# A change to a kernel

A Trainium2 kernel in Tile for eight cores. Each change is traced through the code before it is run; then its result is given, and at the end why.

## The inputs

From the reference program:

~~~python
kernel_name = 'mk_xattn_ffn_d1_seqx_r4_cd7249'
~~~

The reference program's inputs, by name, type and shape, before any split over the cores:

~~~text
x: bfloat16 [64, 128, 256]
ctx_1024: bfloat16 [64, 128, 256]
L0_xattn_Wq: bfloat16 [256, 256]
L0_xattn_bq: bfloat16 [256]
L0_xattn_Wk: bfloat16 [256, 256]
L0_xattn_bk: bfloat16 [256]
L0_xattn_Wv: bfloat16 [256, 256]
L0_xattn_bv: bfloat16 [256]
L0_xattn_Wo: bfloat16 [256, 256]
L0_xattn_bo: bfloat16 [256]
L0_ffn_kernel_router_DE: bfloat16 [256, 8]
L0_ffn_kernel_gating_EDF: bfloat16 [8, 256, 512]
L0_ffn_kernel_up_EDF: bfloat16 [8, 256, 512]
L0_ffn_kernel_down_EFD: bfloat16 [8, 512, 256]
~~~

## The kernel

This version passes the check below.

~~~python
import concourse.tile as tile
import concourse.bass as bass
from concourse import mybir
from concourse.libnrt import PhysicalAddress, logical_to_physical_core_id, get_dma_mask_from_physical
from concourse.masks import make_identity
BF = mybir.dt.bfloat16
F32 = mybir.dt.float32
I32 = mybir.dt.int32
U32 = mybir.dt.uint32
AF = mybir.ActivationFunctionType
ALU = mybir.AluOpType
AX = mybir.AxisListType
ET = mybir.EngineType
NH = 2
T = 4
TOK = T * 128
NE = 8
ND = (2 * TOK - NE) // 128
NB = NE + ND
WC = 3072
NWD = 5
NC = 2
XW = 129
BIG = 1 << 20
def input_shard_spec():
    s = (("core_a", "core_b", "hbm"), None, None)
    return {"x": s, "ctx_1024": s}
def kernel(tc, ins, outs):
    nc = tc.nc
    out = outs[0]
    ov = out.rearrange("(r b) s d -> s r b d", r=8)
    ovr = out.rearrange("(r b) s d -> r b s d", r=8)
    groups = [list(range(8))]
    with (
        tc.sbuf_pool(name="cst", bufs=1) as cst,
        tc.tile_pool(name="dr", bufs=1, space=bass.MemoryType.DRAM) as dr,
        tc.sbuf_pool(name="wk", bufs=2) as wk,
        tc.psum_pool(name="pss", bufs=4) as pss,
        tc.psum_pool(name="psm", bufs=4) as psm,
    ):
        rcv = [nc.dram_tensor(f"rcv{h}", [8, T // NC, 128, 256], BF, kind="Internal") for h in range(NH * NC)]
        res = [cst.tile([128, T, 256], BF, name=f"res{h}") for h in range(NH)]
        with tc.collective(replica_groups=groups, shared_outs=[r[:] for r in rcv], sems=NH * NC) as cc:
            build(tc, nc, ins, ov, ovr, cst, dr, wk, pss, psm, rcv, res, cc)
def build(tc, nc, ins, ov, ovr, cst, dr, wk, pss, psm, rcv, res, cc):
    V, S, G, P, SP = nc.vector, nc.scalar, nc.gpsimd, nc.tensor, nc.sync
    pid = SP.partition_id()
    S.preload_act_table_set("natural_log_exp_and_others")
    x_sb, c_sb = [], []
    for h in range(NH):
        xt = cst.tile([128, T, 256], BF, name=f"x{h}")
        ct = cst.tile([128, T, 256], BF, name=f"c{h}")
        x_sb.append(xt)
        c_sb.append(ct)
    def load_xc(h):
        SP.dma_start(out=x_sb[h][:], in_=ins["x"][h * T:(h + 1) * T].rearrange("b s d -> s b d"))
        S.dma_start(out=c_sb[h][:], in_=ins["ctx_1024"][h * T:(h + 1) * T].rearrange("b s d -> s b d"))
    load_xc(0)
    Wq = cst.tile([128, 2, 256], BF, name="Wq")
    Wk = cst.tile([128, 2, 256], BF, name="Wk")
    Wv = cst.tile([128, 2, 256], BF, name="Wv")
    WoX = cst.tile([128, 2, 264], BF, name="WoX")
    for t_, n_ in ((Wq, "L0_xattn_Wq"), (Wk, "L0_xattn_Wk"), (Wv, "L0_xattn_Wv")):
        SP.dma_start(out=t_[:], in_=ins[n_].rearrange("(k p) n -> p k n", p=128))
    brow = cst.tile([8, 128], BF, name="brow")
    for i, n_ in enumerate(("bq", "bk", "bo")):
        S.dma_start(out=brow[2 * i:2 * i + 2, :], in_=ins["L0_xattn_" + n_].rearrange("(m p) -> m p", p=128))
    bvb = cst.tile([128, 256], BF, name="bvb")
    bob_ = cst.tile([128, 256], BF, name="bob_")
    S.dma_start(out=bob_[:], in_=ins["L0_xattn_bo"][:].partition_broadcast(128))
    S.dma_start(out=bvb[:], in_=ins["L0_xattn_bv"][:].partition_broadcast(128))
    SP.dma_start(out=WoX[:, :, 0:256], in_=ins["L0_xattn_Wo"].rearrange("(k p) n -> p k n", p=128))
    Wr = cst.tile([128, 2, 8], BF, name="Wr")
    S.dma_start(out=Wr[:], in_=ins["L0_ffn_kernel_router_DE"].rearrange("(k p) n -> p k n", p=128))
    for h in range(1, NH):
        load_xc(h)
    NROW = NE * TOK
    xg_d = [nc.dram_tensor(f"xgd{h}", [NROW, XW], I32, kind="Internal") for h in range(NH)]
    y_d = [nc.dram_tensor(f"yd{h}", [2 * TOK, 256], BF, kind="Internal") for h in range(NH)]
    zt = cst.tile([128, XW], I32, name="zt")
    G.memset(zt[:], 0)
    def zfill(h):
        for q in range(0, NROW, 1024):
            a = min(1024, NROW - q) // 128
            SP.dma_start(out=xg_d[h][q:q + a * 128, :].rearrange("(p a) c -> p a c", a=a), in_=zt[:].unsqueeze(1).to_broadcast([128, a, XW]))
    zfill(0)
    We = cst.tile([128, NE, WC], BF, name="We")
    for e in range(NE):
        for o, n_, k in ((0, "kernel_gating_EDF", 2), (1024, "kernel_up_EDF", 2), (2048, "kernel_down_EFD", 4)):
            SP.dma_start(
                out=We[:, e, o:o + 1024].rearrange("p (k n) -> p k n", k=k),
                in_=ins["L0_ffn_" + n_][e].rearrange("(k p) n -> p k n", p=128),
            )
    zfill(1)
    ident = cst.tile([128, 128], BF, name="ident")
    make_identity(nc, ident[:])
    ones = cst.tile([128, 128], BF, name="ones")
    V.memset(ones[:], 1.0)
    tri = cst.tile([128, 128], BF, name="tri")
    G.affine_select(out=tri[:], in_=ones[:], pattern=[[1, 128]], compare_op=ALU.is_gt, fill=0.0, base=0, channel_multiplier=-1)
    def iota_f(name, shape, pattern, base, cm):
        ti = cst.tile(shape, I32, name=name + "_i")
        G.iota(ti[:], pattern=pattern, base=base, channel_multiplier=cm)
        tf = cst.tile(shape, F32, name=name)
        conv.append((tf, ti))
        return tf
    mhalf = cst.tile([128, T], F32, name="mhalf")
    G.memset(mhalf[:], -0.5)
    epsc = cst.tile([128, 1], F32, name="epsc")
    V.memset(epsc[:], 1e-5)
    def scatter(key, **kw):
        i = G.indirect_dma_start(**kw)
        tc.declare_no_dep(i.ins, group=key, reason="the index lists of these scatters are disjoint")
        tc.add_to_no_dep_group(key, i.ins)
        return i
    xr, Vaug = [], []
    for h in range(NH):
        t_ = cst.tile([128, T, 2, XW], I32, name=f"xr{h}")
        G.iota(t_[:, :, :, 128], pattern=[[256, T], [1, 2]], base=0, channel_multiplier=2)
        xr.append(t_)
        va = cst.tile([128, T, 16, 17], BF, name=f"va{h}")
        G.memset(va[:, :, :, 16:17], 1.0)
        Vaug.append(va)
    x2L = [cst.tile([128, T, 264], F32, name=f"x2L{h}") for h in range(NH)]
    mv2 = [cst.tile([128, T, 2], F32, name=f"mvb{h}") for h in range(NH)]
    xb = [cst.tile([128, T, 264], F32, name=f"xb{h}") for h in range(NH)]
    rs2 = [cst.tile([128, T], F32, name=f"rsb{h}") for h in range(NH)]
    wts = [cst.tile([128, T, 2], F32, name=f"wts{h}") for h in range(NH)]
    recs = [cst.tile([128, T, 16], F32, name=f"recs{h}") for h in range(NH)]
    QKV = [None] * NH
    Wc = cst.tile([128, 2, 2, 8], BF, name="Wc")
    MLO = cst.tile([128, 2, 8], BF, name="MLO")
    ebr = cst.tile([128, 8], BF, name="ebr")
    V.memset(ebr[:], 0.0)
    Ms = [cst.tile([128, T, 8], BF, name=f"Ms{h}") for h in range(NH)]
    tops = [cst.tile([128, T, 8], F32, name=f"top{h}") for h in range(NH)]
    idxs = [cst.tile([128, T, 2], I32, name=f"idx{h}") for h in range(NH)]
    ohs = [cst.tile([128, T, 2, 8], F32, name=f"oh{h}") for h in range(NH)]
    late = {(NH - 1, t): cst.tile([128, 16, 16], BF, name=f"ob{t}") for t in range(T - 2, T)}
    def setup_late():
        for tf, ti in conv:
            V.tensor_copy(tf[:], ti[:])
        yield
        sp_ = psm.tile([128, 16], F32, name="mm")
        for k in range(2):
            P.matmul(sp_[:, 0:8], lhsT=ones[:], rhs=Wr[:, k, :], start=(k == 0), stop=(k == 1))
        wc = cst.tile([128, 2, 8], F32, name="wc")
        V.scalar_tensor_tensor(out=wc[:], in0=sp_[:, 0:8].unsqueeze(1).to_broadcast([128, 2, 8]), scalar=-1.0 / 256, in1=Wr[:], op0=ALU.mult, op1=ALU.add)
        V.tensor_copy(Wc[:, 0, :, :], wc[:])
        V.tensor_tensor(out=Wc[:, 1, :, :], in0=wc[:], in1=Wc[:, 0, :, :], op=ALU.subtract)
        bob = cst.tile([128, 2, 128], BF, name="bob")
        for k in range(2):
            V.tensor_scalar(out=bob[:, k, :], in0=ones[:], scalar1=bcol[:, 4 + k:5 + k], scalar2=None, op0=ALU.mult)
        yield
        wot = psm.tile([128, 2, 256], BF, name="mm")
        for kd in range(2):
            for m in range(2):
                P.transpose(wot[:, kd, m * 128:(m + 1) * 128], WoX[:, m, kd * 128:(kd + 1) * 128], ident[:])
        WoT = cst.tile([128, 2, 256], BF, name="WoT")
        V.tensor_copy(WoT[:], wot[:])
        sp2 = psm.tile([128, 16], F32, name="mm")
        for i in range(4):
            P.matmul(sp2[:, 0:8], lhsT=bob[:, i % 2, :], rhs=Wc[:, i // 2, i % 2, :], start=(i == 0), stop=(i == 3))
        for h in range(NH):
            V.tensor_copy(xb[h][:, :, 256:264], sp2[:, 0:8].unsqueeze(1).to_broadcast([128, T, 8]))
        yield
        mps = psm.tile([128, 2, 8], F32, name="mm")
        for m in range(2):
            for i in range(4):
                P.matmul(mps[:, m, :], lhsT=WoT[:, i % 2, m * 128:(m + 1) * 128], rhs=Wc[:, i // 2, i % 2, :], start=(i == 0), stop=(i == 3))
        V.tensor_copy(WoX[:, :, 256:264], mps[:])
        V.tensor_tensor(out=MLO[:], in0=mps[:], in1=WoX[:, :, 256:264], op=ALU.subtract)
        V.tensor_copy(ebr[0:1, :], iota8[0:1, 0, :])
        V.tensor_scalar(out=ebr[0:1, :], in0=ebr[0:1, :], scalar1=float(TOK), scalar2=None, op0=ALU.mult)
        yield
    def rstd(o, var):
        G.tensor_scalar(out=o, in0=var, scalar1=1e-5, scalar2=None, op0=ALU.add)
        G.tensor_tensor(out=o, in0=o, in1=mhalf[:, 0:o.shape[1]], op=ALU.pow)
    bcol = cst.tile([128, 6], F32, name="bcol")
    modd = cst.tile([128, 1], F32, name="modd")
    meven = cst.tile([128, 1], F32, name="meven")
    pi = cst.tile([128, 1], I32, name="pi")
    G.iota(pi[:], pattern=[[0, 1]], base=0, channel_multiplier=1)
    conv = []
    iota8 = iota_f("iota8", [128, 1, 8], [[0, 1], [1, 8]], 0, 0)
    jrow = iota_f("jrow", [128, ND], [[1, ND]], 0, 0)
    b128 = iota_f("b128", [128, 1, T - 1], [[0, 1], [128, T - 1]], 128, 0)
    pcol = iota_f("pcol", [128, 1], [[0, 1]], 0, 1)
    def masks():
        par = cst.tile([128, 1], I32, name="par")
        V.tensor_scalar(out=par[:], in0=pi[:], scalar1=4, scalar2=1, op0=ALU.logical_shift_right, op1=ALU.bitwise_and)
        V.tensor_copy(modd[:], par[:])
        V.tensor_scalar(out=meven[:], in0=modd[:], scalar1=-1.0, scalar2=1.0, op0=ALU.mult, op1=ALU.add)
    def bias_cols():
        bps = psm.tile([128, 8], BF, name="mm")
        P.transpose(bps[:, 0:6], brow[0:6, :], ident[0:6, 0:6])
        V.tensor_copy(bcol[:], bps[:, 0:6])
    def prep(h):
        st = wk.tile([128, T, 6], F32, name="st")
        mv = wk.tile([128, T, 2], F32, name="mv")
        rs = wk.tile([128, T], F32, name="rs")
        nm = wk.tile([128, T], F32, name="nm")
        xn = wk.tile([128, T, 256], BF, name="xn", bufs=1)
        def tp(src, name, eng):
            ps = psm.tile([128, 2, TOK], BF, name="mm")
            for t in range(T):
                for k in range(2):
                    P.transpose(ps[:, k, t * 128:(t + 1) * 128], src[:, t, k * 128:(k + 1) * 128], ident[:])
            o = wk.tile([128, 2, TOK], BF, name=name)
            if eng is S:
                S.copy(o[:], ps[:])
            else:
                V.tensor_copy(o[:], ps[:])
            return o
        for t in range(T):
            V.bn_stats(out=st[:, t, :], in_=x_sb[h][:, t, :])
        for t in range(T):
            V.bn_aggr(out=mv[:, t, :], in_=st[:, t, :])
        S.activation(rs[:], mv[:, :, 1], AF.Ln, bias=epsc[:])
        S.activation(rs[:], rs[:], AF.Exp, scale=-0.5)
        cT = tp(c_sb[h], "cT", S)
        yield
        if h == 0:
            masks()
        V.scalar_tensor_tensor(out=nm[:], in0=mv[:, :, 0], scalar=-1.0, in1=rs[:], op0=ALU.mult, op1=ALU.mult)
        for t in range(T):
            V.tensor_scalar(out=xn[:, t, :], in0=x_sb[h][:, t, :], scalar1=rs[:, t:t + 1], scalar2=nm[:, t:t + 1], op0=ALU.mult, op1=ALU.add)
        if h == 0:
            bias_cols()
        yield
        KT = wk.tile([128, 2, TOK], BF, name="KT")
        def kproj(m):
            ps = psm.tile([128, TOK], F32, name="mm")
            for k in range(2):
                P.matmul(ps[:], lhsT=Wk[:, k, m * 128:(m + 1) * 128], rhs=cT[:, k, :], start=(k == 0), stop=(k == 1))
            S.activation(KT[:, m, :], ps[:], AF.Identity, bias=bcol[:, 2 + m:3 + m])
        xnT = tp(xn, "xnT", V)
        kproj(0)
        yield
        kproj(1)
        Qm = wk.tile([128, 2, T, 2, 128], BF, name="Qm")
        for m in range(2):
            ps = psm.tile([128, TOK], F32, name="mm")
            for k in range(2):
                P.matmul(ps[:], lhsT=Wq[:, k, m * 128:(m + 1) * 128], rhs=xnT[:, k, :], start=(k == 0), stop=(k == 1))
            qt = wk.tile([128, T, 128], BF, name="qt")
            S.activation(qt[:].rearrange("p t q -> p (t q)"), ps[:], AF.Identity, bias=bcol[:, m:m + 1])
            V.tensor_scalar(out=Qm[:, m, :, 0, :], in0=qt[:], scalar1=meven[:], scalar2=None, op0=ALU.mult)
            (G if h else V).tensor_scalar(out=Qm[:, m, :, 1, :], in0=qt[:], scalar1=modd[:], scalar2=None, op0=ALU.mult)
            if m == 1:
                QKV[h] = [KT, Qm, None]
            yield
        va = Vaug[h]
        for t in range(0, T, 2):
            ps = psm.tile([128, 2, 256], F32, name="mm")
            for u in range(2):
                for k in range(2):
                    P.matmul(ps[:, u, :], lhsT=cT[:, k, (t + u) * 128:(t + u + 1) * 128], rhs=Wv[:, k, :], start=(k == 0), stop=(k == 1))
            for u in range(2):
                V.tensor_tensor(out=va[:, t + u, :, 0:16], in0=ps[:, u, :].rearrange("p (a b) -> p a b", b=16), in1=bvb[:].rearrange("p (a b) -> p a b", b=16), op=ALU.add)
            yield
        for t in range(T):
            G.tensor_tensor(out=xb[h][:, t, 0:256], in0=x_sb[h][:, t, :], in1=bob_[:], op=ALU.add)
        QKV[h][2] = tp(x_sb[h], "xT", S)
        yield
    def scores_fast(h, t, g, E_):
        KT, Qm, xT = QKV[h]
        s_ps = pss.tile([128, 512], F32, name="sc")
        for m in range(2):
            P.matmul(
                s_ps[:, m * 256:(m + 1) * 256], lhsT=KT[32 * g:32 * g + 32, m, t * 128:(t + 1) * 128],
                rhs=Qm[32 * g:32 * g + 32, m, t, :, :], start=True, stop=True, tile_position=(32 * g, 0),
            )
        S.activation(E_[:, g].rearrange("p a b c -> p (a b c)"), s_ps[:], AF.Exp, scale=0.25)
    def scores_max(h, t):
        KT, Qm, xT = QKV[h]
        E_ = wk.tile([128, 4, 2, 2, 128], BF, name="E_")
        for g in range(4):
            s_ps = pss.tile([128, 512], F32, name="sc")
            for m in range(2):
                for pr in range(2):
                    P.matmul(
                        s_ps[:, (2 * m + pr) * 128:(2 * m + pr + 1) * 128], lhsT=Qm[32 * g:32 * g + 32, m, t, pr, :],
                        rhs=KT[32 * g:32 * g + 32, m, t * 128:(t + 1) * 128], start=True, stop=True, tile_position=(32 * g, 0),
                    )
            mx = wk.tile([128, 4], F32, name="mx")
            V.tensor_reduce(out=mx[:], in_=s_ps[:].rearrange("p (a b) -> p a b", b=128), axis=AX.X, op=ALU.max)
            V.tensor_scalar(out=mx[:], in0=mx[:], scalar1=-0.25, scalar2=None, op0=ALU.mult)
            Eq = wk.tile([128, 4, 128], BF, name="Eq")
            for i in range(4):
                S.activation(Eq[:, i, :], s_ps[:, i * 128:(i + 1) * 128], AF.Exp, scale=0.25, bias=mx[:, i:i + 1])
            et = psm.tile([128, 4, 128], BF, name="mm")
            for i in range(4):
                P.transpose(et[:, i, :], Eq[:, i, :], ident[:])
            V.tensor_copy(E_[:, g].rearrange("p a b c -> p (a b c)"), et[:].rearrange("p a b -> p (a b)"))
        return E_
    def newE():
        return wk.tile([128, 4, 2, 2, 128], BF, name="E_")
    r0 = [None]
    def pull():
        if r0[0] is not None:
            run(r0[0], 2)
    def av(h, t, E_):
        va = Vaug[h]
        o_ps = psm.tile([128, 16, 17], F32, name="mm")
        for hd in range(16):
            m, g, pr = hd // 8, (hd % 8) // 2, hd % 2
            P.matmul(o_ps[:, hd, :], lhsT=E_[:, g, m, pr, :], rhs=va[:, t, hd, :], start=True, stop=True)
        rec = recs[h][:, t, :]
        V.reciprocal(rec, o_ps[:, :, 16])
        pull()
        ob = late[h, t] if (h, t) in late else wk.tile([128, 16, 16], BF, name="ob")
        V.tensor_tensor(out=ob[:], in0=o_ps[:, :, 0:16], in1=rec.unsqueeze(2).to_broadcast([128, 16, 16]), op=ALU.mult)
        pull()
        return ob
    def ot(ob):
        ops = psm.tile([128, 2, 128], BF, name="mm")
        for k in range(2):
            P.transpose(ops[:, k, :], ob[:, 8 * k:8 * k + 8, :].rearrange("p a b -> p (a b)"), ident[:])
        oT = wk.tile([128, 2, 128], BF, name="oT")
        S.copy(oT[:], ops[:])
        pull()
        return oT
    def x2(h, t, oT):
        xT = QKV[h][2]
        x2p = psm.tile([128, 264], F32, name="mm")
        for k in range(2):
            P.matmul(x2p[:], lhsT=oT[:, k, :], rhs=WoX[:, k, :], start=(k == 0), stop=False)
        for k in range(2):
            P.matmul(x2p[:, 256:264], lhsT=oT[:, k, :], rhs=MLO[:, k, :], start=False, stop=False)
        for i in range(4):
            P.matmul(x2p[:, 256:264], lhsT=xT[:, i % 2, t * 128:(t + 1) * 128], rhs=Wc[:, i // 2, i % 2, :], start=False, stop=(i == 3))
        V.tensor_tensor(out=x2L[h][:, t, :], in0=x2p[:], in1=xb[h][:, t, :], op=ALU.add)
        pull()
        st2 = wk.tile([128, 6], F32, name="st2")
        V.max(out=tops[h][:, t, :], in_=x2L[h][:, t, 256:264])
        V.bn_stats(out=st2[:], in_=x2L[h][:, t, 0:256])
        pull()
        ix = wk.tile([128, 8], U32, name="ix")
        V.max_index(out=ix[:], in_max=tops[h][:, t, :], in_values=x2L[h][:, t, 256:264])
        V.bn_aggr(out=mv2[h][:, t, :], in_=st2[:])
        pull()
        ixf = wk.tile([128, 2, 1], F32, name="ixf")
        V.tensor_copy(ixf[:, :, 0], ix[:, 0:2])
        return ixf
    def rs_act(h, t):
        S.activation(rs2[h][:, t:t + 1], mv2[h][:, t, 1:2], AF.Ln, bias=epsc[:])
        S.activation(rs2[h][:, t:t + 1], rs2[h][:, t:t + 1], AF.Exp, scale=-0.5)
    def onehot(h, t, ixf):
        V.tensor_tensor(out=ohs[h][:, t], in0=iota8[:].to_broadcast([128, 2, 8]), in1=ixf[:].to_broadcast([128, 2, 8]), op=ALU.is_equal)
    def onesum(h, t):
        V.tensor_tensor(out=Ms[h][:, t, :], in0=ohs[h][:, t, 0, :], in1=ohs[h][:, t, 1, :], op=ALU.add)
    def route(h, t, oT):
        onehot(h, t, x2(h, t, oT))
        onesum(h, t)
    def ranks(h, t):
        rp = psm.tile([128, 8], F32, name="mm")
        P.matmul(rp[:], lhsT=ones[:], rhs=ebr[:], start=True, stop=False)
        for j in range(t):
            P.matmul(rp[:], lhsT=ones[:], rhs=Ms[h][:, j, :], start=False, stop=False)
        P.matmul(rp[:], lhsT=tri[:], rhs=Ms[h][:, t, :], start=False, stop=True)
        return rp
    def slots(h, t):
        rp = ranks(h, t)
        A = wk.tile([128, 2, 8], F32, name="A")
        V.tensor_tensor(out=A[:], in0=ohs[h][:, t], in1=rp[:].unsqueeze(1).to_broadcast([128, 2, 8]), op=ALU.mult)
        pull()
        with nc.allow_low_precision(reason="one nonzero integer term per row"):
            V.tensor_reduce(out=idxs[h][:, t, :], in_=A[:], axis=AX.X, op=ALU.add)
        pull()
    def scat(h, t):
        for k in range(2):
            scatter(
                f"sx{h}", out=xg_d[h][:], out_offset=bass.IndirectOffsetOnAxis(ap=idxs[h][:, t, k:k + 1], axis=0),
                in_=xr[h][:, t, k, :], in_offset=None, bounds_check=NROW - 1, oob_is_err=False,
            )
    def ln2(h, t):
        nm2 = wk.tile([128, 1], F32, name="nm2")
        V.scalar_tensor_tensor(out=nm2[:], in0=mv2[h][:, t, 0:1], scalar=-1.0, in1=rs2[h][:, t:t + 1], op0=ALU.mult, op1=ALU.mult)
        pull()
        xrb = xr[h][:].bitcast(BF)
        V.tensor_scalar(out=xrb[:, t, 0, 0:256], in0=x2L[h][:, t, 0:256], scalar1=rs2[h][:, t:t + 1], scalar2=nm2[:], op0=ALU.mult, op1=ALU.add)
        pull()
        G.tensor_copy(xr[h][:, t, 1, 0:128], xr[h][:, t, 0, 0:128])
    def attention_max(h):
        for t in range(T):
            ob = av(h, t, scores_max(h, t))
            if (h, t) in late:
                continue
            route(h, t, ot(ob))
            rs_act(h, t)
            ln2(h, t)
            slots(h, t)
            if h == 0:
                scat(h, t)
    def run(gen, n=1 << 20):
        for _ in range(n):
            if next(gen, run) is run:
                return
    oks = cst.tile([128, NH], F32, name="oks")
    def guard(h):
        ok = wk.tile([128, T * 16], F32, name="ok")
        rv_ = recs[h][:].rearrange("p t a -> p (t a)")
        V.tensor_scalar(out=ok[:], in0=rv_, scalar1=1e-30, scalar2=None, op0=ALU.is_ge)
        V.scalar_tensor_tensor(out=ok[:], in0=rv_, scalar=1e30, in1=ok[:], op0=ALU.is_le, op1=ALU.mult)
        V.tensor_reduce(out=oks[:, h:h + 1], in_=ok[:], axis=AX.X, op=ALU.add)
    def verdict():
        okb = wk.tile([128, 1], BF, name="okb")
        V.tensor_tensor(out=okb[:], in0=oks[:, 0:1], in1=oks[:, 1:2], op=ALU.add)
        fp = psm.tile([128, 1], F32, name="mm")
        P.matmul(fp[:], lhsT=ones[:], rhs=okb[:], start=True, stop=True)
        bad = cst.tile([128, 1], I32, name="bad")
        V.tensor_scalar(out=bad[:], in0=fp[:], scalar1=128.0 * T * 16 * NH - 0.5, scalar2=None, op0=ALU.is_lt)
        return bad
    def b3(ap, n):
        return ap.unsqueeze(2).to_broadcast([128, T, n])
    blk = [None] * NH
    keep = {}
    def kt(shape, dt, name):
        if name not in keep:
            keep[name] = cst.tile(shape, dt, name=name)
        return keep[name]
    def blocktab(h):
        f = lambda n, sh=(128, T, 8), d=F32: wk.tile(list(sh), d, name=n)
        cp = psm.tile([128, 8], F32, name="mm")
        for t in range(T):
            P.matmul(cp[:], lhsT=ones[:], rhs=Ms[h][:, t, :], start=(t == 0), stop=(t == T - 1))
        n = f("n", (128, 8))
        V.tensor_copy(n[:], cp[:])
        yield
        nb4 = f("nb4", (128, 8, T - 1))
        V.tensor_tensor(out=nb4[:], in0=n[:].unsqueeze(2).to_broadcast([128, 8, T - 1]), in1=b128[:].to_broadcast([128, 8, T - 1]), op=ALU.is_gt)
        yield
        nb = f("nb", (128, 8))
        V.tensor_reduce(out=nb[:], in_=nb4[:], axis=AX.X, op=ALU.add)
        yield
        C = f("C", (128, 1, 8))
        V.tensor_tensor_scan(out=C[:, 0, :], data0=nb[:], data1=nb[:], initial=0.0, op0=ALU.add, op1=ALU.bypass)
        yield
        val = kt([128, NB], I32, f"val{h}")
        V.tensor_scalar(out=val[:, 0:NE], in0=n[:], scalar1=pcol[:], scalar2=None, op0=ALU.is_gt)
        yield
        des = kt([128, NB], I32, f"des{h}")
        G.memset(des[:], BIG)
        sh = (128, ND, 8)
        le = f("le", sh)
        bj = lambda ap: ap.unsqueeze(2).to_broadcast(list(sh))
        V.tensor_tensor(out=le[:], in0=C[:].to_broadcast(list(sh)), in1=bj(jrow[:]), op=ALU.is_le)
        yield
        ej = f("ej", (128, ND))
        V.tensor_reduce(out=ej[:], in_=le[:], axis=AX.X, op=ALU.add)
        yield
        le2 = f("le2", sh)
        V.tensor_tensor(out=le2[:], in0=le[:], in1=nb[:].unsqueeze(1).to_broadcast(list(sh)), op=ALU.mult)
        yield
        cx = f("cx", (128, ND))
        V.tensor_reduce(out=cx[:], in_=le2[:], axis=AX.X, op=ALU.add)
        yield
        bjv = f("bjv", (128, ND))
        V.scalar_tensor_tensor(out=bjv[:], in0=jrow[:], scalar=1.0, in1=cx[:], op0=ALU.add, op1=ALU.subtract)
        yield
        V.tensor_scalar(out=bjv[:], in0=bjv[:], scalar1=128.0, scalar2=None, op0=ALU.mult)
        yield
        tab = kt([128, 2, ND], I32, f"tab{h}")
        V.tensor_scalar(out=tab[:, 1, :], in0=ej[:], scalar1=7.0, scalar2=None, op0=ALU.min)
        yield
        rowf = f("rowf", (128, ND))
        V.scalar_tensor_tensor(out=rowf[:], in0=ej[:], scalar=float(TOK), in1=bjv[:], op0=ALU.mult, op1=ALU.add)
        yield
        V.tensor_scalar(out=tab[:, 0, :], in0=rowf[:], scalar1=float(NROW - 128), scalar2=None, op0=ALU.min)
        yield
        V.tensor_tensor(out=le[:], in0=iota8[:].to_broadcast(list(sh)), in1=bj(ej[:]), op=ALU.is_equal)
        yield
        V.tensor_tensor(out=le[:], in0=le[:], in1=n[:].unsqueeze(1).to_broadcast(list(sh)), op=ALU.mult)
        yield
        nj = f("nj", (128, ND))
        V.tensor_reduce(out=nj[:], in_=le[:], axis=AX.X, op=ALU.add)
        yield
        V.tensor_tensor(out=nj[:], in0=nj[:], in1=bjv[:], op=ALU.subtract)
        yield
        V.tensor_scalar(out=val[:, NE:NB], in0=nj[:], scalar1=pcol[:], scalar2=None, op0=ALU.is_gt)
        yield
        blk[h] = (tab, val, des)
    def weights(h):
        f = lambda n, sh=(128, T, 8), d=F32: wk.tile(list(sh), d, name=n)
        top = tops[h]
        ex, den = f("ex"), f("den")
        V.tensor_tensor(out=ex[:], in0=top[:], in1=b3(top[:, :, 0], 8), op=ALU.subtract)
        V.tensor_tensor(out=ex[:], in0=ex[:], in1=b3(rs2[h][:], 8), op=ALU.mult)
        S.activation(ex[:], ex[:], AF.Tanh, scale=0.5)
        V.tensor_scalar(out=den[:], in0=ex[:], scalar1=-1.0, scalar2=1.0, op0=ALU.mult, op1=ALU.add)
        V.reciprocal(den[:], den[:])
        V.scalar_tensor_tensor(out=ex[:], in0=ex[:], scalar=1.0, in1=den[:], op0=ALU.add, op1=ALU.mult)
        sm = f("sm", (128, T))
        V.tensor_reduce(out=sm[:], in_=ex[:], axis=AX.X, op=ALU.add)
        V.reciprocal(sm[:], sm[:])
        d = f("d", (128, T))
        V.tensor_tensor(out=d[:], in0=ex[:, :, 0], in1=ex[:, :, 1], op=ALU.subtract)
        V.tensor_tensor(out=d[:], in0=d[:], in1=sm[:], op=ALU.mult)
        S.activation(d[:], d[:], AF.Tanh, scale=0.5)
        for k in range(2):
            V.tensor_scalar(out=wts[h][:, :, k], in0=d[:], scalar1=0.5 - k, scalar2=0.5, op0=ALU.mult, op1=ALU.add)
    xsl, wdl = [[], []], [[], []]
    wds = []
    def fetch_x(h):
        xv = xg_d[h][:].rearrange("(e r) c -> r e c", r=TOK)
        for q in range(0, NE, 4):
            if ("xs", h, q) not in keep:
                keep["xs", h, q] = wk.tile([128, 4, XW], I32, name="xs", bufs=4)
            SP.dma_start(out=keep["xs", h, q][:], in_=xv[0:128, q:q + 4, :])
    def load_x(h):
        for q in range(0, NE, 4):
            xg = keep["xs", h, q]
            for i in range(4):
                xsl[h].append(xg[:, i, :])
    def load_des(h):
        tab, val, des = blk[h]
        for q in range(0, NE, 4):
            V.copy_predicated(des[:, q:q + 4], val[:, q:q + 4], keep["xs", h, q][:, :, 128])
    def load_w(h, lo, hi):
        tab, val, des = blk[h]
        for i in range(lo, hi):
            er = nc.values_load(tab[0:1, 1, i:i + 1], engines=(ET.SP,), min_val=0, max_val=7, skip_runtime_bounds_check_because="clamped to the last expert")
            rr = nc.values_load(tab[0:1, 0, i:i + 1], engines=(ET.SP,), min_val=0, max_val=NROW - 128, skip_runtime_bounds_check_because="clamped to the last block")
            if ("w", h, i) not in keep:
                keep["w", h, i] = (wk.tile([128, XW], I32, name="xg", bufs=8), wk.tile([128, 1, WC], BF, name="wd", bufs=NWD))
            xg, wd = keep["w", h, i]
            SP.dma_start(out=xg[:], in_=xg_d[h][bass.ds(rr, 128), :])
            SP.dma_start(out=wd[:], in_=We[:, bass.ds(er, 1), :])
    def load_d(h, lo, hi):
        tab, val, des = blk[h]
        for i in range(lo, hi):
            xg, wd = keep["w", h, i]
            V.copy_predicated(des[:, NE + i:NE + i + 1], val[:, NE + i:NE + i + 1], xg[:, 128:129])
            xsl[h].append(xg[:])
            wdl[h].append(wd[:, 0, :])
    def trans(xg):
        xb_ = xg.bitcast(BF)
        tp_ = psm.tile([128, 2, 128], BF, name="mm")
        for k in range(2):
            P.transpose(tp_[:, k, :], xb_[:, k * 128:(k + 1) * 128], ident[:])
        xgT = wk.tile([128, 2, 128], BF, name="xgT", bufs=4)
        V.tensor_copy(xgT[:], tp_[:])
        return xgT
    def up_gate(xgT, w):
        gp = pss.tile([128, 512], F32, name="sc")
        up = pss.tile([128, 512], F32, name="sc")
        for ps, o in ((gp, 0), (up, 1024)):
            for m in range(4):
                for k in range(2):
                    P.matmul(ps[:, m * 128:(m + 1) * 128], lhsT=w[:, o + k * 512 + m * 128:o + k * 512 + m * 128 + 128], rhs=xgT[:, k, :], start=(k == 0), stop=(k == 1))
        sl = wk.tile([128, 512], BF, name="sl", bufs=3)
        S.activation(sl[:], gp[:], AF.Silu)
        hT = wk.tile([128, 4, 128], BF, name="hT", bufs=3)
        V.tensor_tensor(out=hT[:].rearrange("p a b -> p (a b)"), in0=up[:], in1=sl[:], op=ALU.mult)
        return hT
    def down(h, j, hT, w):
        yp = psm.tile([128, 256], F32, name="mm")
        for k in range(4):
            P.matmul(yp[:], lhsT=hT[:, k, :], rhs=w[:, 2048 + k * 256:2048 + (k + 1) * 256], start=(k == 0), stop=(k == 3))
        ys = wk.tile([128, 256], BF, name="ys", bufs=4)
        S.copy(ys[:], yp[:])
        scatter(
            f"sy{h}", out=y_d[h][:], out_offset=bass.IndirectOffsetOnAxis(ap=blk[h][2][:, j:j + 1], axis=0),
            in_=ys[:], in_offset=None, bounds_check=2 * TOK - 1, oob_is_err=False,
        )
    def weight(h, j):
        return We[:, j, :] if j < NE else wdl[h][j - NE]
    def moe(jobs, after=None):
        jobs = list(jobs)
        tq = [trans(xsl[h][j]) for h, j in jobs[:2]]
        prev = None
        for i, (h, j) in enumerate(jobs):
            w = weight(h, j)
            cur = (h, j, up_gate(tq.pop(0), w), w)
            if i + 2 < len(jobs):
                h2, j2 = jobs[i + 2]
                tq.append(trans(xsl[h2][j2]))
            if prev is not None:
                down(*prev)
            if after and i - 1 in after:
                after[i - 1]()
            prev = cur
            yield
        down(*prev)
        yield
    def gather_y(h):
        yv = y_d[h][:].rearrange("(t p k) d -> p t (k d)", p=128, k=2)
        yc = wk.tile([128, T, 2, 256], BF, name="yc", bufs=1)
        for c in range(NC):
            t0, t1 = c * T // NC, (c + 1) * T // NC
            SP.dma_start(out=yc[:, t0:t1].rearrange("p t k d -> p t (k d)"), in_=yv[:, t0:t1])
        keep["yc"] = yc
    def combine(h, t):
        yc = keep["yc"]
        tmp = wk.tile([128, 256], F32, name="tmp")
        V.scalar_tensor_tensor(out=tmp[:], in0=yc[:, t, 0, :], scalar=wts[h][:, t, 0:1], in1=x2L[h][:, t, 0:256], op0=ALU.mult, op1=ALU.add)
        V.scalar_tensor_tensor(out=res[h][:, t, :], in0=yc[:, t, 1, :], scalar=wts[h][:, t, 1:2], in1=tmp[:], op0=ALU.mult, op1=ALU.add)
    def send(h, c):
        t0, t1 = c * T // NC, (c + 1) * T // NC
        i = h * NC + c
        for arm in tc.SwitchCoreId([ET.Pool]):
            me = arm.logical % 8
            here = int(arm) % 128
            if me == 0:
                cc.wait_entry_barrier(synchronizes=[rcv[i][:]])
            else:
                dst = logical_to_physical_core_id(arm.logical - me, arm.node_id_4)
                pa = PhysicalAddress.from_phys(dst, node_id=arm.node_id_4)
                cc.remote_dma(rcv[i][me].rearrange("b s d -> s b d"), res[h][:, t0:t1, :], remote_sem=cc.sems[i], pid=pa.pnc, routing_id=pa.rid, dma_engine_mask=get_dma_mask_from_physical(here, dst))
        SP.dma_start(out=ov[:, 0, h * T + t0:h * T + t1, :], in_=res[h][:, t0:t1, :])
    def receive(h):
        for c in range(NC):
            t0, t1 = c * T // NC, (c + 1) * T // NC
            i = h * NC + c
            for arm in tc.SwitchCoreId([ET.Pool]):
                here = int(arm) % 128
                if arm.logical % 8 == 0:
                    tot = 0
                    for r in range(1, 8):
                        ph = logical_to_physical_core_id(arm.logical + r, arm.node_id_4)
                        tot += bin(get_dma_mask_from_physical(ph, here)).count("1")
                    cc.wait_inc(cc.sems[i], tot, acquire=[rcv[i][:]])
            SP.dma_start(out=ovr[1:8, h * T + t0:h * T + t1], in_=rcv[i][1:8], cond=(pid < 1), cond_hint=True)
    def chain(*gens):
        for g_ in gens:
            yield from g_
    tiles = [(h, t) for h in range(NH) for t in range(T)]
    NT = len(tiles)
    with tc.manual_schedule(engines={ET.PE, ET.Activation, ET.DVE, ET.Pool}):
        p0 = prep(0)
        run(p0, 5)
        p1 = prep(1)
        def first(g_):
            next(g_)
            yield
        ext = chain(p0, first(p1), setup_late(), p1)
        Es, obs, oTs = {}, {}, {}
        ok = lambda i: 0 <= i < NT
        for i in range(NT):
            Es[i] = newE()
            scores_fast(*tiles[i], 0, Es[i])
            if ok(i - 3):
                rs_act(*tiles[i - 3])
            scores_fast(*tiles[i], 1, Es[i])
            scores_fast(*tiles[i], 2, Es[i])
            if ok(i - 2):
                oTs[i - 2] = ot(obs.pop(i - 2))
            if ok(i - 3):
                ln2(*tiles[i - 3])
            run(ext, 1)
            if ok(i - 1):
                obs[i - 1] = av(*tiles[i - 1], Es.pop(i - 1))
            scores_fast(*tiles[i], 3, Es[i])
            if ok(i - 3):
                slots(*tiles[i - 3])
                if i - 3 < T:
                    scat(*tiles[i - 3])
                if i - 3 == T - 1:
                    fetch_x(0)
            if ok(i - 2):
                route(*tiles[i - 2], oTs.pop(i - 2))
            if i - 1 == T:
                guard(0)
            run(ext, (4, 3)[i] if i < 2 else 2)
        av(*tiles[NT - 1], Es.pop(NT - 1))
        guard(1)
        bad = verdict()
    flag = nc.values_load(bad[0:1, 0:1], min_val=0, max_val=1, skip_runtime_bounds_check_because="result of a comparison")
    with tc.If(flag > 0):
        attention_max(0)
        attention_max(1)
        fetch_x(0)
    load_x(0)
    def rest_of_b(i):
        if i == 0:
            for h, t in late:
                keep["oT", t] = ot(late[h, t])
        if i in (1, 2):
            t = T - 3 + i
            route(NH - 1, t, keep["oT", t])
        if i == 3:
            rstd(rs2[NH - 1][:, T - 3:T], mv2[NH - 1][:, T - 3:T, 1])
            for t in range(T - 3, T):
                ln2(NH - 1, t)
        if i in (4, 5, 6):
            slots(NH - 1, T - 7 + i)
        if i == 6:
            for t in range(T):
                scat(NH - 1, t)
            fetch_x(NH - 1)
    rest = [(0, i) for i in range(NWD, ND)], [(1, i) for i in range(ND)]
    with tc.manual_schedule(engines={ET.PE, ET.SP}):
        jobs = [(0, j) for j in range(NB)] + [(1, j) for j in range(NB)]
        hooks = {NB - 1: lambda: gather_y(0), NB + 9: lambda: receive(0)}
        for t in range(T):
            hooks[NB + 3 + t // 2] = lambda t=t: [combine(0, t - 1), combine(0, t)]
        hooks[NB + 5] = lambda: [send(0, c) for c in range(NC)]
        m1 = moe(jobs, hooks)
        for i in range(len(jobs) + 1):
            run(m1, 1)
            if i == 0:
                run(blocktab(0))
                load_des(0)
                load_w(0, 0, NWD)
                load_d(0, 0, NWD)
            rest_of_b(i)
            if i == 8:
                weights(0)
            if i == 10:
                weights(1)
            if i == 9:
                run(blocktab(1))
                load_x(1)
                load_des(1)
            r_ = rest[i >= NB]
            if i >= NE and r_:
                h_, d_ = r_.pop(0)
                load_w(h_, d_, d_ + 1)
                load_d(h_, d_, d_ + 1)
    gather_y(1)
    for c in range(NC):
        for t in range(c * T // NC, (c + 1) * T // NC):
            combine(1, t)
        send(1, c)
    receive(1)
~~~

## The check

Each version is built for the chip and then run in the instruction-level simulator with its race detector on. The run must end, and the outputs must be finite and agree with the reference within bounds. A version can fail by a data race, a semaphore race, a deadlock, NaN or inf, wrong values, a read of memory that it has not written, or a refusal by the build. The simulator fills memory that was never written with NaN and refuses most reads of bytes that still belong to an earlier tile. Tile gives a tile its slot at its first write; tiles of one tag take their slots in the order in which the code first writes them, while other ready work may be reordered; a deadlock over slots is found when the kernel is built.

## Change 1, to the kernel above

~~~diff
--- before.py
+++ after.py
@@ -92,6 +92,11 @@
                 in_=ins["L0_ffn_" + n_][e].rearrange("(k p) n -> p k n", p=128),
             )
     zfill(1)
+    wp_d = nc.dram_tensor("wpd", [NE, 128, WC], BF, kind="Internal")
+    def pack(lo, hi):
+        for e in range(lo, hi):
+            SP.dma_start(out=wp_d[e], in_=We[:, e, :])
+    pack(0, 4)
     ident = cst.tile([128, 128], BF, name="ident")
     make_identity(nc, ident[:])
     ones = cst.tile([128, 128], BF, name="ones")
@@ -461,7 +466,9 @@
         yield
         V.tensor_scalar(out=bjv[:], in0=bjv[:], scalar1=128.0, scalar2=None, op0=ALU.mult)
         yield
-        tab = kt([128, 2, ND], I32, f"tab{h}")
+        tab = kt([128, 3, ND], I32, f"tab{h}")
+        V.tensor_copy(tab[:, 2, :], ej[:])
+        yield
         V.tensor_scalar(out=tab[:, 1, :], in0=ej[:], scalar1=7.0, scalar2=None, op0=ALU.min)
         yield
         rowf = f("rowf", (128, ND))
@@ -522,11 +529,16 @@
         for i in range(lo, hi):
             er = nc.values_load(tab[0:1, 1, i:i + 1], engines=(ET.SP,), min_val=0, max_val=7, skip_runtime_bounds_check_because="clamped to the last expert")
             rr = nc.values_load(tab[0:1, 0, i:i + 1], engines=(ET.SP,), min_val=0, max_val=NROW - 128, skip_runtime_bounds_check_because="clamped to the last block")
+            when, src = {}, We[:, bass.ds(er, 1), :]
+            if h or i >= NWD:
+                cr = nc.values_load(tab[0:1, 2, i:i + 1], engines=(ET.SP,), min_val=0, max_val=8, skip_runtime_bounds_check_because="number of experts that end before this block")
+                src = wp_d[bass.ds(er, 1)].rearrange("e p c -> p e c")
+                when = dict(cond=(cr < NE), cond_hint=True)
             if ("w", h, i) not in keep:
                 keep["w", h, i] = (wk.tile([128, XW], I32, name="xg", bufs=8), wk.tile([128, 1, WC], BF, name="wd", bufs=NWD))
             xg, wd = keep["w", h, i]
             SP.dma_start(out=xg[:], in_=xg_d[h][bass.ds(rr, 128), :])
-            SP.dma_start(out=wd[:], in_=We[:, bass.ds(er, 1), :])
+            SP.dma_start(out=wd[:], in_=src, **when)
     def load_d(h, lo, hi):
         tab, val, des = blk[h]
         for i in range(lo, hi):
@@ -672,8 +684,10 @@
         attention_max(1)
         fetch_x(0)
     load_x(0)
+    pack(4, NE)
     def rest_of_b(i):
         if i == 0:
+            scat(NH - 1, 0)
             for h, t in late:
                 keep["oT", t] = ot(late[h, t])
         if i in (1, 2):
@@ -685,9 +699,8 @@
                 ln2(NH - 1, t)
         if i in (4, 5, 6):
             slots(NH - 1, T - 7 + i)
-        if i == 6:
-            for t in range(T):
-                scat(NH - 1, t)
+            scat(NH - 1, T - 7 + i)
+        if i == 10:
             fetch_x(NH - 1)
     rest = [(0, i) for i in range(NWD, ND)], [(1, i) for i in range(ND)]
     with tc.manual_schedule(engines={ET.PE, ET.SP}):
@@ -704,6 +717,11 @@
                 load_des(0)
                 load_w(0, 0, NWD)
                 load_d(0, 0, NWD)
+            r_ = rest[i >= NB]
+            if i >= NE and r_:
+                h_, d_ = r_.pop(0)
+                load_w(h_, d_, d_ + 1)
+                load_d(h_, d_, d_ + 1)
             rest_of_b(i)
             if i == 8:
                 weights(0)
@@ -711,13 +729,9 @@
                 weights(1)
             if i == 9:
                 run(blocktab(1))
+            if i == 10:
                 load_x(1)
                 load_des(1)
-            r_ = rest[i >= NB]
-            if i >= NE and r_:
-                h_, d_ = r_.pop(0)
-                load_w(h_, d_, d_ + 1)
-                load_d(h_, d_, d_ + 1)
     gather_y(1)
     for c in range(NC):
         for t in range(c * T // NC, (c + 1) * T // NC):
~~~

### Trace

1. Hunks in the diff's order.
   - (a) New DRAM tensor `wp_d` [8,128,3072] BF, `pack(lo, hi)` on SP, and `pack(0, 4)` after `zfill(1)`.
   - (b) `tab{h}` grows from [128,2,7] to [128,3,7] I32, with one DVE copy of `ej` into row 2 and one more `yield`.
   - (c) `load_w`: for `h or i >= NWD` a third register `cr` is loaded, the source of `wd` becomes `wp_d`, and the DMA gets `cond=(cr < NE)`.
   - (d) `pack(4, NE)` after `load_x(0)`.
   - (e) `scat(1, t)` moves to i = 0, 4, 5, 6, and `fetch_x(1)` to i = 10.
   - (f) The `rest` block moves before `rest_of_b`, and `load_x(1)`/`load_des(1)` move from i = 9 to i = 10.

2. Constants: TOK = 512, ND = (1024-8)//128 = 7, NB = 15, NWD = 5, NROW = 4096. The tag `wd` has 5 slots of 6144 bytes, `xg` has 8 and `xs` has 4.

3. Hunk (a). Who writes `wp_d[e]` before its first read? `pack(0, 4)` and `pack(4, NE)` write all eight rows from `We[:, e, :]`. Both precede every `load_w` in the code. `We` is written by the loop just above. The read `wp_d[bass.ds(er, 1)]` comes later. Being on one SP queue would not order it, because the Trainium skill's DMA page says two DMAs are ordered only by the completion semaphore. Tile tracks the RAW through its access history, as it does for `xg_d`, and `wp_d` has no `declare_no_dep`. Closed.

4. Shape: `wp_d[ds(er,1)]` is [1,128,3072], rearranged to [128,1,3072], which equals `wd`. The partition dimension of the SBUF side stays dim 0, and rows are 6144 contiguous bytes. Legal for a plain HWDGE copy.

5. Hunk (b). `ej` counts experts with C <= j, so it lies in 0..8. The copy casts F32 to I32 on DVE, exactly. Row 2 is written before `blk[h]` is set, and `run(blocktab(h))` exhausts the generator, so the extra `yield` shifts nothing. Growth is 28 bytes a tile before padding. Row 1 holds min(ej, 7), so `er` stays in 0..7; `max_val=8` holds for `cr`.

6. Hunk (e). Are the indices ready at `scat(1, 0)`? Tile (1,0) is index 4; at i = 7 of the attention loop `ln2(*tiles[4])` and `slots(*tiles[4])` run. If the fallback runs, `attention_max(1)` rewrites both before the scatter. For t = 1, 2, 3, `ln2` runs at i = 3 and `slots(1, T-7+i)` at i = 4, 5, 6, each just before its `scat`. All four scatters precede `fetch_x(1)` at i = 10. The group `sx1` drops only scatter-to-scatter edges. Closed.

7. Hunk (f). At i = 10 `rest_of_b(10)` fetches, then `load_x(1)` finds `keep["xs", 1, q]`, and `load_des(1)` finds the `blk[1]` made at i = 9. The first use of `xsl[1]` is the trans of job 15, done in the trip i = 13. The `xs` tag receives 2 + 2 tiles for 4 slots. No missing name.

8. Can the SP order in the manual schedule now lock? `rest[0]` is (0,5) at i = 8 and (0,6) at i = 9. `wd`(0,5) takes the slot of (0,0), whose last reader is `down` of job 8, issued at i = 9. `wd`(0,6) waits for job 9. `fetch_x(1)` now stands behind both on SP, but jobs 8 and 9 need nothing from it; PE first needs it at i = 13.
   - Middle: (1,0) at i = 15 takes the slot of job 10, already done.
   - Last: (1,5) at i = 20 takes the slot of (1,0), freed by job 23 at i = 24, and (1,6) that of job 24. Both jobs have their inputs loaded at i = 15 and 16, so no cycle forms. `xg` with 8 slots is read by trans two jobs ahead and copied earlier, also without a cycle.

9. Hunk (c). When is the conditional DMA skipped? It is skipped when ej = 8, that is, j >= the total of extra blocks. There are 1024 choices over 8 experts, 128 on average. An extra block exists for each threshold 128, 256, 384 that n exceeds. With roughly balanced routing about four experts pass 128, so the total is likely near 4. Then blocks j = 5, 6 for h = 0, and several late ones for h = 1, are skipped. Only an imbalance giving all 7 blocks in both halves would skip none.

10. What happens to a skipped block? Nothing else writes `wd`(0,5). Yet `load_d` appends `wd[:, 0, :]`, and job 13 always runs `up_gate` and `down`, reading `w` as `lhsT` and `rhs`. Its slot holds the weights that tile (0,0) received.

11. Could values suffer? Each slot was first filled by an unconditional load (h = 0, i < 5), so the stale bytes are finite weights. For ej = 8, `nj` is 0 - bjv <= -128, so `val` is 0, `des` stays 2^20 and the scatter drops the rows by its bounds check. No wrong value and no NaN reach an output.

12. Is the read itself admitted? The check "refuses most reads of bytes that still belong to an earlier tile". With the DMA skipped, the new tile's bytes were never written under that tile; they are still (0,0)'s. The guard `if h or i >= NWD` protects only against never-written memory, not against ownership. The passing code's conditional DMA in `receive` writes DRAM output that nothing reads afterwards, so it gives no cover. Whether the simulator counts a skipped DMA as a takeover of the slot is not in the printed lines; as the check is worded, it is not one. Finding: a stale-tile read at job 13, or at the first skipped block after it.

13. Weighing. Ordering, indices, shapes and slots close. The one open fault is the PE read of `wd` after a skipped load, likely to be met because most draws leave some of the seven blocks empty. The doubt is how the simulator treats ownership under `cond`; if it accepts the slot, the version should pass, since the results are discarded. The forecast is a refused read of another tile's data.

Verdict before the run: it reads memory that it has not written, or goes out of bounds (chance of passing: 42 in 100).

### Result

The version read memory that it had not written, or went out of bounds.

~~~text
concourse.bass_interp.WorkerFailure: Worker process crashed during simulation: 1 (exit code 1), 2 (exit code 1), 3 (exit code 1), 4 (exit code 1), 5 (exit code 1), 6 (exit code 1), 7 (exit code 1), 8 (exit code 1)
Worker 1 raised RuntimeError: Attempt to read data for sbuf tensor wd_2634 (id: 341) accessed memory that's potentially conflicting with
- wd_2168 (line 538, id: 285)
(The other workers' errors are in this exception's `raised`, and on stderr.)
~~~

## Trying a fix

Step 12 found this: `wd_2634` (id 341) is the tile whose load was skipped, and `wd_2168` (id 285, line 538) the earlier tile of tag `wd` still holding the bytes. Every conditional tile needs an unconditional first write of all 3072 columns.

~~~diff
--- before.py
+++ after.py
@@ -539,4 +539,6 @@
             xg, wd = keep["w", h, i]
             SP.dma_start(out=xg[:], in_=xg_d[h][bass.ds(rr, 128), :])
+            if when:
+                G.memset(wd[:], 0)
             SP.dma_start(out=wd[:], in_=src, **when)
     def load_d(h, lo, hi):
~~~

The memset takes the slot and writes every byte, so a skipped load leaves finite zeros under the new tile, and a load that runs overwrites them after a tracked wait. Nine memsets join Pool, which is outside the manual schedule; each waits for matmuls already placed, so no cycle is expected. No space is added. The remaining risk is a second fault behind the refused read, perhaps in the conditional load or the moved scatters. Chance of passing: 83 in 100.

The patched version passed the check.

The run confirms that an unconditional write under the new tile ends the refusal; it was not run on a chip. By the code the patch only quiets the check: a skipped block's result is discarded with or without the memset. It gives up a direct load: each of the nine now waits for a Pool memset, even when it is not skipped. "each waits for matmuls already placed" is false in code order: (0,5), (0,6), (1,5) and (1,6) wait for `down` of jobs 8, 9, 23 and 24, all issued later.

## Why change 1 failed

The deciding rule is the check's, "refuses most reads of bytes that still belong to an earlier tile", and the result shows that a DMA skipped by `cond` does not take the slot over. Before the change the load into `wd` was unconditional, so every new tile wrote all its bytes before `up_gate` and `down` read them.

By the code only the checker objects: the old bytes are finite weights, `val` is 0, `des` stays `BIG`, and the scatter's bounds check drops the rows. No chip run shows this.

The trace in hindsight. The forecast was right, and for the right cause. Step 12 decided it, on the facts of steps 9 to 11. Step 12 left open how the simulator treats ownership when `cond` skips the DMA, and step 9 rested on likely routing: the result settles that a skipped load does not take the slot over and that such a block did occur. Which block met it first is not shown; (0,5) at job 13 is likely. The patched version passed with the load still conditional, which bears this out.

To carry over. When a load into a rotating pool tile becomes conditional, check whether the tile is read on the skipped path: a finite old value and a discarded result do not satisfy the simulator's ownership check.
